# A change to a kernel

A Trainium2 kernel in raw Bass. Each change is traced through the code before it is run; then its result is given, and at the end why.

## The inputs

From the reference program:

~~~python
kernel_name = 'mk_prb_d1_jaxref_r8_f0496d'
_drawn_inputs = setup_inputs
def setup_inputs(seed: int=0):
    np.random.seed(seed)
    _w = jnp.asarray
    def _L0_attn_setup():
        import jax, jax.numpy as jnp
        import numpy as np
        import math
        NUM_HEADS = 16
        def get_slopes(n):
            def pow2(n):
                start = 2 ** (-2 ** (-(math.log2(n) - 3)))
                return [start * start ** i for i in range(n)]
            if math.log2(n).is_integer():
                return pow2(n)
            c = 2 ** math.floor(math.log2(n))
            return pow2(c) + get_slopes(2 * c)[0::2][:n - c]
        key = jax.random.key(seed)
        ks = jax.random.split(key, 5)
        B, T, C = (2, 256, 128)
        return {'x': jax.random.normal(ks[0], (B, T, C), dtype=jnp.float32), 'W_qkv': jax.random.normal(ks[1], (C, 3 * C), dtype=jnp.float32) * 0.02, 'b_qkv': jax.random.normal(ks[2], (3 * C,), dtype=jnp.float32) * 0.02, 'W_proj': jax.random.normal(ks[3], (C, C), dtype=jnp.float32) * 0.02, 'b_proj': jax.random.normal(ks[4], (C,), dtype=jnp.float32) * 0.02}
    _L0_attn_in = _L0_attn_setup()
    def _L0_ffn_setup():
        import jax, jax.numpy as jnp
        import numpy as np
        B, S, D_MODEL, D_FF, E, R, TOP_K = (4, 256, 128, 512, 8, 16, 2)
        key = jax.random.key(seed)
        ks = jax.random.split(key, 9)
        sd = 1.0 / np.sqrt(D_MODEL)
        return {'hidden_states': jax.random.normal(ks[0], (B, S, D_MODEL), jnp.float32), 'wi': jax.random.normal(ks[1], (D_FF, D_MODEL), jnp.float32) * sd, 'bi': jax.random.normal(ks[2], (D_FF,), jnp.float32) * 0.01, 'wo': jax.random.normal(ks[3], (D_MODEL, D_FF), jnp.float32) * (1.0 / np.sqrt(D_FF)), 'bo': jax.random.normal(ks[4], (D_MODEL,), jnp.float32) * 0.01, 'lora_A': jax.random.normal(ks[5], (E, R, D_MODEL), jnp.float32) * sd, 'lora_B': jax.random.normal(ks[6], (E, D_FF, R), jnp.float32) * 0.02, 'gate_w': jax.random.normal(ks[7], (E, D_MODEL), jnp.float32) * sd, 'gate_b': jax.random.normal(ks[8], (E,), jnp.float32) * 0.01}
    _L0_ffn_in = _L0_ffn_setup()
    _d = {'L0_attn_x': _L0_attn_in['x'], 'L0_attn_W_qkv': _L0_attn_in['W_qkv'], 'L0_attn_b_qkv': _L0_attn_in['b_qkv'], 'L0_attn_W_proj': _L0_attn_in['W_proj'], 'L0_attn_b_proj': _L0_attn_in['b_proj'], 'L0_ffn_wi': _L0_ffn_in['wi'], 'L0_ffn_bi': _L0_ffn_in['bi'], 'L0_ffn_wo': _L0_ffn_in['wo'], 'L0_ffn_bo': _L0_ffn_in['bo'], 'L0_ffn_lora_A': _L0_ffn_in['lora_A'], 'L0_ffn_lora_B': _L0_ffn_in['lora_B'], 'L0_ffn_gate_w': _L0_ffn_in['gate_w'], 'L0_ffn_gate_b': _L0_ffn_in['gate_b']}
    _x0 = _d['L0_attn_x']
    _d['L0_attn_x'] = jax.random.normal(jax.random.fold_in(jax.random.key(seed), 1), (4, 1024, 128), dtype=_x0.dtype)
    del _x0
    return _d
def setup_inputs(seed=0):
    import zlib
    import numpy as np
    out = dict(_drawn_inputs(seed))
    spreads = {}
    factors = {'L0_attn_W_qkv': 8.0,
     'L0_attn_b_qkv': 8.0,
     'L0_attn_W_proj': 8.0,
     'L0_attn_b_proj': 3.608,
     'L0_ffn_bi': 8.0,
     'L0_ffn_bo': 6.361,
     'L0_ffn_gate_b': 26.795}
    for name, (base, spread) in spreads.items():
        noise = np.random.default_rng([zlib.crc32(name.encode()), seed]).standard_normal(out[name].shape)
        drawn = base * np.exp(spread * noise) if base else spread * noise
        out[name] = jnp.asarray(drawn.astype(out[name].dtype))
    for name, factor in factors.items():
        out[name] = (out[name] * factor).astype(out[name].dtype)
    return out
~~~

## The kernel

This version passes the check below. Parts that the changes do not touch are left out, as marked.

~~~python
from contextlib import ExitStack
import numpy as np
import concourse.bass as bass
from concourse import mybir
F32 = mybir.dt.float32
BF16 = mybir.dt.bfloat16
ALU = mybir.AluOpType
ACT = mybir.ActivationFunctionType
AX_X = mybir.AxisListType.X
P = 128
B, T, C, H, D = 4, 1024, 128, 16, 8
E, R, F = 8, 16, 512
NT = T // P
TILES = B * NT
CT = 4
CHUNK = CT * P
CHUNKS = TILES // CT
PAIRS = H // 2
UNITS = B * PAIRS
COMBOS_Q = (0, 0, 1, 1, 0, 2)
COMBOS_K = (0, 1, 0, 1, 2, 0)
NC = len(COMBOS_Q)
QK = NC * D
MX = 3
BR = 12
MAIN = 2 * (QK + MX)
ALL = MAIN + 2 * BR
STEP = 32
RING = 3
PROBS = 8
LAG = 2
VP = 32
M_STEPS = 5
LOADS = 7
HALVES = 2 * NT * 2
EPS = 1e-5
SCALE = 1.0 / float(np.sqrt(D))
BV, BP, BO, GB = 0, C, 2 * C, 3 * C
BQ, BK, BI = 0, 1, 2
XV, XA, XG = 0, C, 2 * C
XW = 2 * C + E
FIRST_HALVES = [(v, a, j, h) for v, a in ((0, 0), (0, 1), (1, 0)) for j in range(NT) for h in range(2)]
FFN_STEPS = 3 * (F // P)
EARLY_HALVES = {CHUNKS - 2: [0] * 6 + [1] * (FFN_STEPS - 6) + [4] + [1] * CT,
                CHUNKS - 1: [0] * 2 + [2] * (FFN_STEPS - 2) + [4] + [2] * CT}
EARLY_SUM = sum(sum(v) for v in EARLY_HALVES.values())
def wait(eng, sem, value):
    if isinstance(value, int) and value <= 0:
        return
    eng.wait_ge(sem, value)
def chunks(body, eng, ends=1):
    for c in range(ends):
        body(c, c % 2)
    with eng.Fori(0, CHUNKS // 2 - ends) as t:
        for k in range(ends, ends + 2):
            body(t * 2 + k, k % 2)
    for c in range(CHUNKS - ends, CHUNKS):
        body(c, c % 2)
def build(nc, x, w_q, w_k, w_x, w_i, w_b, w_o, w_p, bias_rows, bias_cols, ident_in, iota_in,
          q_rows, k_rows, const_rows, factors, out):
    with ExitStack() as ctx:
        def sb(name, shape, dt=F32):
            return ctx.enter_context(nc.sbuf_tensor(name, shape, dt))
        def sem(name):
            return ctx.enter_context(nc.semaphore(name))
        q_parts = nc.dram_tensor("q_parts", (UNITS, 2, NC, D, T), BF16, kind="Internal").ap()
        k_parts = nc.dram_tensor("k_parts", (UNITS, 2, NC, D, T), BF16, kind="Internal").ap()
# ... lines 68 to 70 left out
        brow = sb("brow", [P, 3 * C + E])
        bcol = sb("bcol", [P, 6])
        ident = sb("ident", [P, P])
        ident_b = sb("ident_b", [P, P], BF16)
# ... lines 75 to 79 left out
        v_stage = sb("v_stage", [P, RING, NT, 2, VP])
        m_min = sb("m_min", [P, 2, NT])
        m_pad = sb("m_pad", [P, P], BF16)
        nought = sb("nought", [P, 2, NT])
        psum = ctx.enter_context(nc.psum_tensor("psum", [P, 8, 512], F32))
        k_blank = sem("k_stage_blank")
        v_zero = sem("v_stage_blank")
# ... lines 87 to 89 left out
        with ExitStack() as ph:
            def tmp(name, shape, dt=F32):
                return ph.enter_context(nc.sbuf_tensor(name, shape, dt))
# ... lines 93 to 121 left out
            W_LOADS = 11
            LN_STEPS = 6
            GROUPS = (slice(0, NT), slice(NT, TILES))
            def centre(dve, b):
                g = slice(b * NT, (b + 1) * NT)
                dve.wait_ge(s_x[b], 16)
                nc.vector.tensor_reduce(sums[:, g], acc[:, g, :], AX_X, ALU.add).then_inc(s_sum, 1)
                dve.wait_ge(s_sum, b + 1)
                nc.vector.tensor_scalar(mean[:, g], sums[:, g], 1.0 / C, None, ALU.mult).then_inc(s_mean, 1)
                dve.wait_ge(s_mean, b + 1)
                nc.vector.tensor_tensor(
                    xc[:, g, :], acc[:, g, :], mean[:, g].unsqueeze(2).to_broadcast([P, NT, C]),
                    ALU.subtract).then_inc(s_xc, 1)
            def square(act, b):
                act.wait_ge(s_xc, b + 1)
                for n in range(b * NT, (b + 1) * NT):
                    nc.scalar.activation(heads_out[:, n % NT, b * C:(b + 1) * C], xc[:, n, :], ACT.Square,
                                         accum_out=ssq[:, n:n + 1]).then_inc(s_ssq, 1)
            def variance(dve, k):
                g = GROUPS[k]
                dve.wait_ge(s_ssq, g.stop)
                nc.vector.tensor_scalar(var[:, g], ssq[:, g], 1.0 / C, EPS, ALU.mult, ALU.add).then_inc(s_chain, 1)
            def root_of(act, k):
                act.wait_ge(s_chain, LN_STEPS * k + 1)
                nc.scalar.activation(root[:, GROUPS[k]], var[:, GROUPS[k]], ACT.Sqrt).then_inc(s_root, 1)
            def refine(dve, k):
                g, done = GROUPS[k], LN_STEPS * k + 1
                dve.wait_ge(s_root, k + 1)
                nc.vector.reciprocal(rinv[:, g], root[:, g]).then_inc(s_chain, 1)
                dve.wait_ge(s_chain, done + 1)
                nc.vector.tensor_tensor(quo[:, g], var[:, g], rinv[:, g], ALU.mult).then_inc(s_chain, 1)
                dve.wait_ge(s_chain, done + 2)
                nc.vector.tensor_tensor(total[:, g], quo[:, g], root[:, g], ALU.add).then_inc(s_chain, 1)
                dve.wait_ge(s_chain, done + 3)
                nc.vector.tensor_scalar(root2[:, g], total[:, g], 0.5, None, ALU.mult).then_inc(s_chain, 1)
                dve.wait_ge(s_chain, done + 4)
                nc.vector.reciprocal(rstd[:, g], root2[:, g]).then_inc(s_chain, 1)
            def wait_norms(eng):
                eng.wait_ge(s_xc, B)
                eng.wait_ge(s_chain, LN_STEPS * len(GROUPS))
            norms = Steps()
            norms.centre, norms.square, norms.variance, norms.root_of = centre, square, variance, root_of
            norms.refine, norms.wait = refine, wait_norms
            with nc.Block() as block:
                x_v = x.rearrange("b (n p) d -> b p n d", p=P)
                @block.sync
                def _(sp):
                    for b in range(B):
                        sp.dma_start(acc[:, b * NT:(b + 1) * NT, :], x_v[b]).then_inc(s_x[b], 16)
                    for dst, src in ((wq, w_q), (wk, w_k), (wx, w_x), (wi, w_i), (wb, w_b), (wp, w_p),
                                     (brow, bias_rows), (bcol, bias_cols), (ident, ident_in)):
                        sp.dma_start(dst[:, :], src).then_inc(s_w, 16)
                    sp.dma_start(wo[:, :, :], w_o).then_inc(s_w, 16)
                    sp.dma_start(iota[:, :, :], iota_in).then_inc(s_w, 16)
                @block.gpsimd
                def _(pool):
                    nc.gpsimd.memset(k_stage[:, :, :, :, :], 0.0).then_inc(k_blank, 1)
                    nc.gpsimd.memset(v_stage[:, :, :, :, :], 0.0).then_inc(v_zero, 1)
                    pool.wait_ge(v_zero, 1)
                    nc.gpsimd.memset(v_stage[:, :, :, :, D:D + 1], 1.0).then_inc(v_zero, 1)
                    nc.gpsimd.memset(m_pad[:, :], 0.0).then_inc(v_zero, 1)
                    nc.gpsimd.memset(nought[:, :, :], 0.0).then_inc(v_zero, 1)
                    pool.wait_ge(v_zero, 4)
                @block.vector
                def _(dve):
                    centre(dve, 0)
                    variance(dve, 0)
                    refine(dve, 0)
                    dve.wait_ge(s_w, 16 * W_LOADS)
                    nc.vector.tensor_copy(ident_b[:, :], ident[:, :]).then_inc(s_const, 1)
                    nc.vector.tensor_scalar(bqs[:, :], bcol[:, BQ:BQ + 1], SCALE, None, ALU.mult).then_inc(s_const, 1)
                    nc.vector.tensor_scalar(bo2[:, :], brow[:, BO:BO + C], 2.0, None, ALU.mult).then_inc(s_const, 1)
                @block.scalar
                def _(act):
                    square(act, 0)
                    root_of(act, 0)
            phase1(nc, ph, sem, psum, acc, values, brow, bcol, ident, xc, wq, wk, wx, wi, wb, wo, iota,
                   bqs, bo2, rstd, norms, q_parts, k_parts, steps)
        phase2(nc, sem, psum, values, heads_out, ident, ident_b, k_stage, q_stage, v_stage, factor,
               acc, wp, out, steps)
class Steps:
    pass
def number(t, v):
    return t * RING + v
def slot_of(v):
    return v % RING
def fill(t, v):
    return t + (v // RING + 1)
def unit_steps(nc, sem, sb, psum, k_stage, q_stage, v_stage, factor, negmax, m_min, m_pad, nought, values, ident_b,
               k_blank, q_parts, k_parts, q_rows, k_rows, const_rows, factors):
    fixed = sem("fixed_rows_staged")
# ... lines 213 to 228 left out
    def products(a):
        return slice(a * QK, (a + 1) * QK)
    def most(a):
        return slice(2 * QK + a * MX, 2 * QK + (a + 1) * MX)
    def bias(a):
        return slice(MAIN + a * BR, MAIN + (a + 1) * BR)
    def stage_fixed(sp):
        sp.wait_ge(k_blank, 1)
        for slot in range(RING):
            for a in range(2):
                sp.dma_start(q_stage[bias(a), slot], q_bias).then_inc(fixed, 16)
                for form in range(2):
                    sp.dma_start(k_stage[most(a), slot, a, form], bits[0, 0:MX]).then_inc(fixed, 16)
    def stage(sp, t, v):
# ... lines 243 to 249 left out
        for a in range(2):
# ... lines 251 to 254 left out
            sp.dma_start(
                k_stage[bias(a), slot, a],
                k_bias[bass.ds(u % PAIRS, 1), a].rearrange("o r f t -> (o r) f t")).then_inc(staged[slot], 16)
    def max_half(pe, t, v, a, j, h, bank):
        u, slot = number(t, v), slot_of(v)
        if j == 0 and a == 0 and h == 0:
            pe.wait_ge(staged[slot], fill(t, v) * (LOADS * 16))
        if isinstance(u, int) and u == 0 and a == 0 and j == 0 and h == 0:
            pe.wait_ge(fixed, 16 * RING * 6)
        for s0, s1, form, rows in regions_by_keys(j, h):
            ins = nc.tensor.matmul(
                psum[:, bank, s0 - h * 512:s1 - h * 512],
                q_stage[0:rows, slot, j * P:(j + 1) * P],
                k_stage[0:rows, slot, a, form, s0:s1], start=True, stop=True)
        ins.then_inc(half_ready, 1)
    def first_half(pe, v, a, j, h, bank):
        wait(pe, half_used, v * HALVES + (a * NT + j) * 2 + h - 1)
        max_half(pe, 0, v, a, j, h, bank + h)
    def reduce_half(dve, t, v, a, j, h, bank):
        u, slot = number(t, v), slot_of(v)
        dve.wait_ge(half_ready, u * HALVES + (a * NT + j) * 2 + h + 1)
        nc.vector.tensor_reduce(negmax[:, slot, a, j, h:h + 1], psum[:, bank, :], AX_X, ALU.max,
                                negate=True).then_inc(half_used, 1)
        if a == 1 and j == NT - 1 and h == 1:
            dve.wait_ge(half_used, (u + 1) * HALVES)
            wait(dve, m_chain, u * M_STEPS)
            nc.vector.tensor_tensor(m_min[:, :, :], negmax[:, slot, :, :, 0], negmax[:, slot, :, :, 1],
                                    ALU.min).then_inc(m_ready, 1)
    def stage_maxima(sp, t, v):
        u, slot = number(t, v), slot_of(v)
        wait(sp, mt_copied, u + 1)
        sp.dma_start(q_stage[2 * QK:MAIN, slot, :], m_rows[:, :]).then_inc(m_staged[slot], 16)
    def stage_values(pool, t, v):
        u, slot = number(t, v), slot_of(v)
        wait(pool, pv_done, (u - RING + 1) * NT)
        nc.gpsimd.tensor_copy(
            v_stage[:, slot, :, :, 0:D].rearrange("p n a d -> p (n a) d"),
            values[:, bass.ds(u, 1)].rearrange("p o n a d -> p (o n a) d")).then_inc(v_staged, 1)
    def part_maxima(pool, t, v):
        u, slot = number(t, v), slot_of(v)
        k = [0]
        def link(ins):
            ins.then_inc(m_chain, 1)
            k[0] += 1
            wait(pool, m_chain, u * M_STEPS + k[0])
        wait(pool, m_ready, u + 1)
        wait(pool, mt_ready, u)
        link(nc.gpsimd.tensor_tensor(m_parts[:, :, 0], m_min[:, :, :], nought[:, :, :], ALU.add))
        link(nc.gpsimd.tensor_tensor(m_rest[:, 0], m_min[:, :, :], m_parts[:, :, 0], ALU.subtract))
        link(nc.gpsimd.tensor_tensor(m_parts[:, :, 1], m_rest[:, 0], nought[:, :, :], ALU.add))
        link(nc.gpsimd.tensor_tensor(m_rest[:, 1], m_rest[:, 0], m_parts[:, :, 1], ALU.subtract))
        link(nc.gpsimd.tensor_tensor(m_parts[:, :, 2], m_rest[:, 1], nought[:, :, :], ALU.add))
    def turn_maxima(pe, t, v, bank):
        u = number(t, v)
        pe.wait_ge(m_chain, (u + 1) * M_STEPS)
        nc.tensor.transpose(psum[:, bank].bitcast(BF16)[:, 0:P], m_pad[:, :],
                            ident_b[:, :]).then_inc(mt_ready, 1)
    def copy_maxima(act, t, v, bank):
        u = number(t, v)
        act.wait_ge(mt_ready, u + 1)
        if not (isinstance(t, int) and v == 0):
            act.wait_ge(m_staged[slot_of(v - 1)], fill(t, v - 1) * 16)
        nc.scalar.activation(m_rows[:, :], psum[:, bank].bitcast(BF16)[0:48, 0:P], ACT.Copy).then_inc(mt_copied, 1)
    steps = Steps()
    steps.stage_fixed, steps.stage, steps.stage_maxima, steps.stage_values = stage_fixed, stage, stage_maxima, stage_values
# ... lines 320 to 325 left out
def phase1(nc, ph, sem, psum, acc, values, brow, bcol, ident, xc, wq, wk, wx, wi, wb, wo, iota,
           bqs, bo2, rstd, norms, q_parts, k_parts, steps):
    def tmp(name, shape, dt=F32):
        return ph.enter_context(nc.sbuf_tensor(name, shape, dt))
    xn = tmp("xn", [P, 2, CT, C])
    xnT = tmp("xnT", [P, 2, CHUNK])
# ... lines 332 to 362 left out
    vx_ready = sem("vx_in_psum")
    vx_copied = sem("vx_copied")
    split = sem("split_chain")
    parts_out = [sem("q_parts_stored"), sem("k_parts_stored")]
# ... lines 367 to 369 left out
    mt_ready = sem("masked_t_in_psum")
    mt_copied = sem("masked_t_copied")
    in_ready = sem("inter_in_psum")
    in1_used = sem("first_relu")
    in2_used = sem("second_relu")
    hid_ready = sem("hidden_ready")
    y_ready = sem("ffn_in_psum")
    y_chain = sem("ffn_out_chain")
    NF = F // P
    SWAPPED, SHIFTED = 12, 14
    PICK = 18
    def beyond(c):
        return isinstance(c, int) and c >= CHUNKS
    def early(c):
        return isinstance(c, int) and c in EARLY_HALVES
    with nc.Block() as block:
        @block.gpsimd
        def _(pool):
            def norm(c, par):
                wait(pool, xt_ready, c - 1)
                if isinstance(c, int) and c == NT // CT:
                    norms.wait(pool)
                nc.gpsimd.tensor_tensor(
                    xn[:, par], xc[:, bass.ds(c * CT, CT), :],
                    rstd[:, bass.ds(c * CT, CT)].unsqueeze(2).to_broadcast([P, CT, C]), ALU.mult).then_inc(xn_ready, 1)
            def residual(c):
                nc.gpsimd.tensor_tensor(
                    acc[:, bass.ds(c * CT, CT), :], acc[:, bass.ds(c * CT, CT), :],
                    brow[:, BP:BP + C].unsqueeze(1).to_broadcast([P, CT, C]), ALU.add).then_inc(res_ready, 1)
            def mask(c, par):
                wait(pool, vx_copied, (c + 1) * CT)
                wait(pool, pick, c * PICK + SWAPPED)
                wait(pool, mt_ready, 2 * c)
                for j, sel in enumerate((hot[:, 0], swap[:, :])):
                    nc.gpsimd.tensor_tensor(
                        masked[:, j].rearrange("p n (e r) -> p (n e) r", r=R),
                        xa[:, par].rearrange("p n (e r) -> p (n e) r", r=R),
                        sel.rearrange("p n e -> p (n e)").unsqueeze(2).to_broadcast([P, CT * E, R]),
                        ALU.mult).then_inc(mask_ready, 1)
            def hidden(c, fs):
                for f in fs:
                    wait(pool, in2_used, c * NF + f + 1)
                    if f == 0:
                        wait(pool, y_ready, c)
                    nc.gpsimd.tensor_tensor(hid[:, f], relu[:, f % 2, 0], relu[:, f % 2, 1],
                                            ALU.add).then_inc(hid_ready, 1)
            norm(0, 0)
            norm(1, 1)
            mask(0, 0)
            def body(c, par):
                if not beyond(c + 2):
                    norm(c + 2, par)
                hidden(c, range(NF // 2))
                if not beyond(c + 1):
                    mask(c + 1, 1 - par)
                hidden(c, range(NF // 2, NF))
                residual(c)
            chunks(body, pool, 2)
            steps.stage_values(pool, 0, 0)
            steps.stage_values(pool, 0, 1)
            steps.part_maxima(pool, 0, 0)
        @block.tensor
        def _(pe):
            def turn_x(c, par):
                pe.wait_ge(xn_ready, c + 1)
                wait(pe, xt_copied, c)
                for n in range(CT):
                    last = nc.tensor.transpose(psum[:, 0, n * P:(n + 1) * P], xn[:, par, n], ident[:, :])
                last.then_inc(xt_ready, 1)
            def products(c, par):
                pe.wait_ge(xt_copied, c + 1)
                for j, w in enumerate((wq, wk)):
                    wait(pe, qk_copied, 2 * c + j - 1)
                    nc.tensor.matmul(psum[:, 1 + j, :], w[:, :], xnT[:, par], start=True, stop=True).then_inc(qk_ready, 1)
                if not (isinstance(c, int) and c < 2):
                    pe.wait_ge(mt_copied, 2 * c)
                for n in range(CT):
                    wait(pe, vx_copied, c * CT + n - 1)
                    nc.tensor.matmul(psum[:, 3 + n % 2, 0:XW], xnT[:, par, n * P:(n + 1) * P], wx[:, :],
                                     start=True, stop=True).then_inc(vx_ready, 1)
            def turn_masked(c):
                if isinstance(c, int) and c == 0:
                    pe.wait_ge(vx_copied, 2 * CT)
                for j in range(2):
                    pe.wait_ge(mask_ready, 2 * c + j + 1)
                    for n in range(CT):
                        last = nc.tensor.transpose(psum[:, 3 + j, n * P:(n + 1) * P], masked[:, j, n], ident[:, :])
                    last.then_inc(mt_ready, 1)
            halves = iter(FIRST_HALVES)
            taken = {c: iter(plan) for c, plan in EARLY_HALVES.items()}
            def maxima(c):
                if early(c):
                    for _ in range(next(taken[c])):
                        steps.first_half(pe, *next(halves), 0)
            def hidden(c, par):
                pe.wait_ge(mt_copied, 2 * c + 2)
                if isinstance(c, int) and c == CHUNKS - 2:
                    pe.wait_ge(qk_copied, 2 * CHUNKS)
                def first_expert(f):
                    wait(pe, in2_used, c * NF + f - 1)
                    fs = slice(f * P, (f + 1) * P)
                    nc.tensor.matmul(psum[:, 6 + f % 2, :], wi[:, fs], xnT[:, par], start=True, stop=False)
                    maxima(c)
                    nc.tensor.matmul(psum[:, 6 + f % 2, :], wb[:, fs], maskedT[:, 0], start=False,
                                     stop=True).then_inc(in_ready, 1)
                    maxima(c)
                def second_expert(f):
                    pe.wait_ge(in1_used, c * NF + f + 1)
                    fs = slice(f * P, (f + 1) * P)
                    nc.tensor.matmul(psum[:, 6 + f % 2, :], wb[:, fs], maskedT[:, 1], start=False, stop=True,
                                     skip_group_check=True).then_inc(in_ready, 1)
                    maxima(c)
                for f in range(0, NF, 2):
                    first_expert(f)
                    first_expert(f + 1)
                    second_expert(f)
                    second_expert(f + 1)
            def output(c):
                wait(pe, y_chain, 2 * c - 1)
                pe.wait_ge(hid_ready, (c + 1) * NF)
                for n in range(CT):
                    for f in range(NF):
                        last = nc.tensor.matmul(psum[:, 5, n * P:(n + 1) * P], hid[:, f, n * P:(n + 1) * P],
                                                wo[:, f], start=(f == 0), stop=(f == NF - 1))
                    maxima(c)
                last.then_inc(y_ready, 1)
            for c in range(2):
                turn_x(c, c)
                products(c, c)
            turn_masked(0)
            def body(c, par):
                hidden(c, par)
                if not beyond(c + 2):
                    turn_x(c + 2, par)
                if not beyond(c + 1):
                    turn_masked(c + 1)
                if not beyond(c + 2):
                    products(c + 2, par)
                maxima(c)
                output(c)
# ... lines 510 to 512 left out
        def _(act):
            def copy_x(c, par):
                act.wait_ge(xt_ready, c + 1)
                wait(act, in_ready, 2 * NF * (c - 1))
                nc.scalar.activation(xnT[:, par], psum[:, 0, :], ACT.Copy).then_inc(xt_copied, 1)
            def copy_qk(c, par):
                for j, (bias, scale) in enumerate(((bqs[:, :], SCALE), (bcol[:, BK:BK + 1], 1.0))):
                    act.wait_ge(qk_ready, 2 * c + j + 1)
                    wait(act, split, 10 * (c - 1) - 5 * (1 - j))
                    nc.scalar.activation(proj[:, par, j], psum[:, 1 + j, :], ACT.Identity, bias=bias,
                                         scale=scale).then_inc(qk_copied, 1)
            def gate(c):
                act.wait_ge(pick, c * PICK + SHIFTED)
                nc.scalar.activation(expd[:, :, :], shifted[:, :, :], ACT.Exp).then_inc(exps, 1)
                nc.scalar.activation(egap[:, :], gap[:, :], ACT.Exp).then_inc(exps, 1)
            def copy_masked(c):
                wait(act, in_ready, 2 * NF * c)
                for j in range(2):
                    act.wait_ge(mt_ready, 2 * c + j + 1)
                    nc.scalar.activation(maskedT[:, j], psum[:, 3 + j, :], ACT.Copy).then_inc(mt_copied, 1)
            def body(c, par):
                for f in range(0, NF, 2):
                    for k in range(2):
                        act.wait_ge(in_ready, 2 * (c * NF + f) + k + 1)
                        wait(act, hid_ready, c * NF + f + k - 1)
                        nc.scalar.activation(relu[:, k, 0], psum[:, 6 + k, :], ACT.Relu,
                                             bias=bcol[:, BI + f + k:BI + f + k + 1]).then_inc(in1_used, 1)
                    for k in range(2):
                        act.wait_ge(in_ready, 2 * (c * NF + f) + k + 3)
                        nc.scalar.activation(relu[:, k, 1], psum[:, 6 + k, :], ACT.Relu,
                                             bias=bcol[:, BI + f + k:BI + f + k + 1]).then_inc(in2_used, 1)
                    if f == 0 and not beyond(c + 1):
                        gate(c + 1)
                if not beyond(c + 2):
                    copy_x(c + 2, par)
                if not beyond(c + 1):
                    copy_masked(c + 1)
                if not beyond(c + 2):
                    copy_qk(c + 2, par)
            copy_x(0, 0)
            norms.square(act, 1)
            copy_qk(0, 0)
            norms.square(act, 2)
            copy_x(1, 1)
            norms.square(act, 3)
            norms.root_of(act, 1)
            copy_masked(0)
            gate(0)
            copy_qk(1, 1)
            chunks(body, act, 2)
            steps.copy_maxima(act, 0, 0, 2)
        @block.vector
        def _(dve):
            def copy_products(c, par):
                for n in range(CT):
                    dve.wait_ge(vx_ready, c * CT + n + 1)
                    bank = psum[:, 3 + n % 2]
                    nc.vector.tensor_tensor(
                        values[:, bass.ds((c // 2) * PAIRS, PAIRS), bass.ds((c % 2) * CT + n, 1)].rearrange(
                            "p u o a d -> p (u o) (a d)"),
                        bank[:, XV:XV + C].rearrange("p (u w) -> p u w", u=PAIRS),
                        brow[:, BV:BV + C].rearrange("p (u w) -> p u w", u=PAIRS), ALU.add)
                    nc.vector.tensor_tensor(logit[:, par, n], bank[:, XG:XG + E], brow[:, GB:GB + E], ALU.add)
                    if n == 0:
                        wait(dve, mask_ready, 2 * c - 2)
                    nc.vector.tensor_copy(xa[:, par, n], bank[:, XA:XA + C]).then_inc(vx_copied, 1)
            def split_qk(c, par):
                for j in range(2):
# ... lines 581 to 592 left out
            def wide(a):
                return a.unsqueeze(2).to_broadcast([P, CT, E])
            def linker(c, step):
                def link(ins):
                    ins.then_inc(pick, 1)
                    step[0] += 1
                    dve.wait_ge(pick, c * PICK + step[0])
                return link
            def choose(c, par):
                step = [0]
                link = linker(c, step)
                wait(dve, mask_ready, 2 * c)
                dve.wait_ge(vx_copied, CT * (c + 1))
                link(nc.vector.tensor_reduce(top[:, 0], logit[:, par], AX_X, ALU.max))
                source = logit[:, par]
                for j in range(2):
                    link(nc.vector.tensor_tensor(below[:, :, :], source, wide(top[:, j]), ALU.is_lt))
                    link(nc.vector.scalar_tensor_tensor(
                        cand[:, :, :].rearrange("p n e -> p (n e)"), below[:, :, :].rearrange("p n e -> p (n e)"),
                        float(E), iota[:, :, :].rearrange("p n e -> p (n e)"), ALU.mult, ALU.add))
                    link(nc.vector.tensor_reduce(first[:, j], cand[:, :, :], AX_X, ALU.min))
                    link(nc.vector.tensor_tensor(hot[:, j], iota[:, :, :], wide(first[:, j]), ALU.is_equal))
                    if j == 0:
                        link(nc.vector.scalar_tensor_tensor(
                            rest[:, :, :].rearrange("p n e -> p (n e)"), hot[:, 0].rearrange("p n e -> p (n e)"),
                            -3e38, logit[:, par].rearrange("p n e -> p (n e)"), ALU.mult, ALU.add))
                        link(nc.vector.tensor_reduce(top[:, 1], rest[:, :, :], AX_X, ALU.max))
                        source = rest[:, :, :]
                link(nc.vector.tensor_tensor(swap[:, :, :], hot[:, 1], hot[:, 0], ALU.subtract))
                assert step[0] == SWAPPED
                link(nc.vector.tensor_tensor(shifted[:, :, :], logit[:, par], wide(top[:, 0]), ALU.subtract))
                link(nc.vector.tensor_tensor(gap[:, :], top[:, 1], top[:, 0], ALU.subtract))
                assert step[0] == SHIFTED
            def gate_sum(c, par):
                step = [SHIFTED]
                link = linker(c, step)
                dve.wait_ge(exps, 2 * c + 2)
                wait(dve, y_chain, 2 * (c - 1))
                link(nc.vector.tensor_reduce(esum[:, :], expd[:, :, :], AX_X, ALU.add))
                link(nc.vector.reciprocal(einv[:, :], esum[:, :]))
                link(nc.vector.tensor_scalar(etop[:, :], egap[:, :], 1.0, None, ALU.add))
                link(nc.vector.tensor_tensor(vsum[:, par], etop[:, :], einv[:, :], ALU.mult))
                assert step[0] == PICK
            def add_output(c, par):
                wait(dve, y_chain, 2 * c)
                dve.wait_ge(y_ready, c + 1)
                nc.vector.tensor_tensor(outb[:, :, :], psum[:, 5, :].rearrange("p (n d) -> p n d", n=CT),
                                        bo2[:, :].unsqueeze(1).to_broadcast([P, CT, C]), ALU.add).then_inc(y_chain, 1)
                dve.wait_ge(y_chain, 2 * c + 1)
                dve.wait_ge(res_ready, c + 1)
                for n in range(CT):
                    tile = acc[:, bass.ds(c * CT + n, 1), :].rearrange("p o d -> p (o d)")
                    last = nc.vector.scalar_tensor_tensor(tile, outb[:, n], vsum[:, par, n:n + 1], tile,
                                                          ALU.mult, ALU.add)
                last.then_inc(y_chain, 1)
            for b in range(1, B):
                norms.centre(dve, b)
            copy_products(0, 0)
            choose(0, 0)
            norms.variance(dve, 1)
            copy_products(1, 1)
            norms.refine(dve, 1)
            split_qk(0, 0)
            gate_sum(0, 0)
            choose(1, 1)
            split_qk(1, 1)
            halves = iter(FIRST_HALVES)
            def body(c, par):
                if early(c):
                    for _ in range(sum(EARLY_HALVES[c])):
                        half = next(halves)
                        steps.reduce_half(dve, 0, *half, half[-1])
                if not beyond(c + 1):
                    gate_sum(c + 1, 1 - par)
                if not beyond(c + 2):
                    copy_products(c + 2, par)
                    choose(c + 2, par)
                    split_qk(c + 2, par)
                add_output(c, par)
            chunks(body, dve, 2)
            dve.wait_ge(y_chain, 2 * CHUNKS)
        @block.sync
        def _(sp):
            def store(c):
                for j, (dst, combos) in enumerate(((q_parts, COMBOS_Q), (k_parts, COMBOS_K))):
                    view = dst.rearrange("(b u) a c d t -> b c (u a) d t", b=B)
                    sp.wait_ge(split, 10 * c + 5 * j + 5)
                    for m, part in enumerate(combos):
                        sp.dma_start(
                            view[bass.ds(c // 2, 1), m, :, :, bass.ds((c % 2) * CHUNK, CHUNK)].rearrange(
                                "o g d t -> (o g) d t"),
                            parts[:, j, part]).then_inc(parts_out[j], 16)
            steps.stage_fixed(sp)
            first = NT // CT
            for c in range(first):
                store(c)
            for j in range(2):
                sp.wait_ge(parts_out[j], 16 * NC * first)
            steps.stage(sp, 0, 0)
            steps.stage(sp, 0, 1)
            with sp.Fori(0, CHUNKS - first) as c:
                store(c + first)
            for j in range(2):
                sp.wait_ge(parts_out[j], 16 * NC * CHUNKS)
            steps.stage_maxima(sp, 0, 0)
def phase2(nc, sem, psum, values, heads_out, ident, ident_b, k_stage, q_stage, v_stage, factor,
           acc, wp, out, steps):
    with ExitStack() as ph:
        def tmp(name, shape, dt=F32):
            return ph.enter_context(nc.sbuf_tensor(name, shape, dt))
# ... lines 703 to 721 left out
        EARLY = CHUNKS - NT // CT
        TURN_BANK = [4] * (EARLY + 1) + [0]
        OUT_BANK = [5] * (EARLY + 1) + [1]
        TILE_STEPS = 2 * NT
        y_ps = psum[:, 6]
        IN_TURN = (7, 4, 5)
        TURNS = HALVES + 2
        Y_STEP, M_STEP = 4, 6
        Y_TURN, M_TURN = 4 * (Y_STEP + 1), 4 * (M_STEP + 1) + 1
        LAST_TURN = (UNITS - 1 + Y_TURN) % len(IN_TURN)
        def bank_of(v, turn):
            return IN_TURN[(v + turn) % len(IN_TURN)]
        def half_turn(i, k):
            n = 4 * i + k
            return n + (n >= Y_TURN) + (n + 1 >= M_TURN)
        def half_of(t, v, i, k):
            j, h = 2 * (i % CT) + k // 2, k % 2
            if i < CT:
                return None if beyond(t, v + 1) else (t, v + 1, 1, j, h)
            return None if beyond(t, v + 2) else (t, v + 2, 0, j, h)
        def beyond(t, v):
            return isinstance(t, int) and v >= UNITS
        def final(t, v):
            return isinstance(t, int) and v == UNITS - 1
        def units(body, eng):
            body(0, 0)
            body(0, 1)
            with eng.Fori(0, (UNITS - 5) // RING) as t:
                for v in range(2, RING + 2):
                    body(t, v)
            for v in range(UNITS - 3, UNITS):
                body(0, v)
        with nc.Block() as block:
            @block.sync
            def _(sp):
                def body(t, v):
                    if not beyond(t, v + 2):
                        steps.stage(sp, t, v + 2)
                    if not beyond(t, v + 1):
                        steps.stage_maxima(sp, t, v + 1)
                units(body, sp)
                for c in range(CHUNKS):
                    sp.wait_ge(out_added, c + 1)
                    sp.dma_start(out.rearrange("b (n p) d -> p (b n) d", p=P)[:, c * CT:(c + 1) * CT, :],
                                 acc[:, c * CT:(c + 1) * CT, :]).then_inc(stored, 16)
                sp.wait_ge(stored, 16 * CHUNKS)
            @block.gpsimd
            def _(pool):
                def norm_y(t, v):
                    u = number(t, v)
                    pool.wait_ge(y_inverse, u + 1)
                    for a in range(2):
                        nc.gpsimd.tensor_tensor(
                            heads_out[:, :, bass.ds(u * 2 * D + a * D, D)].rearrange("p (c q) d -> p c q d", c=2),
                            y_turned[:, :, 2 * a:2 * a + 2, 0:D].rearrange("p q c d -> p c q d"),
                            y_inv[:, :, 2 * a:2 * a + 2].rearrange("p q c -> p c q").unsqueeze(3).to_broadcast(
                                [P, 2, CT, D]), ALU.mult).then_inc(y_done, 1)
                def body(t, v):
                    u, slot = number(t, v), slot_of(v)
                    for i in range(NT):
                        c = i // CT
                        wait(pool, e_ready, u * TILE_STEPS + 2 * i + c + 1)
                        tile = probs[:, (2 * i + c) % PROBS, :, (i % CT) * P:(i % CT + 1) * P]
                        nc.gpsimd.tensor_tensor(
                            tile, tile,
                            factor[:, slot],
                            ALU.mult).then_inc(d_ready, 1)
                        if i == 1 and not beyond(t, v + 2):
                            steps.stage_values(pool, t, v + 2)
                        if i == NT // 2 and not beyond(t, v + 1):
                            steps.part_maxima(pool, t, v + 1)
                        if i == 5 and not (isinstance(t, int) and v == 0):
                            norm_y(t, v - 1)
                units(body, pool)
                norm_y(0, UNITS - 1)
            @block.tensor
            def _(pe):
# ... lines 799 to 826 left out
                def wait_turn(t, v, turn):
# ... lines 828 to 841 left out
                    else:
                        n = prev - (prev > Y_TURN) - (prev > M_TURN)
                        wait(pe, steps.half_used, HALVES * (pu + 1) + 16 + n + 1)
                def turn_y(t, v, bank):
                    u = number(t, v)
                    pe.wait_ge(y_copied, u + 1)
                    for q in range(CT):
                        ins = nc.tensor.transpose(psum[:, bank, q * P:(q + 1) * P], y_cols[:, q * P:(q + 1) * P], ident[:, :])
                    ins.then_inc(yt_ready, 1)
# ... lines 851 to 863 left out
                def project(c):
                    pe.wait_ge(turn_copied, c + 1)
                    wait(pe, out_added, c)
                    for n in range(CT):
                        ins = nc.tensor.matmul(psum[:, OUT_BANK[c], n * P:(n + 1) * P],
                                               turned[:, c % 2, n * P:(n + 1) * P], wp[:, :], start=True, stop=True)
                    ins.then_inc(out_ready, 1)
# ... lines 871 to 873 left out
                def body(t, v):
                    start = isinstance(t, int) and v == 0
                    for i in range(NT):
                        def max_part(k):
                            half = half_of(t, v, i, k)
                            if half is not None:
                                wait_turn(t, v, half_turn(i, k))
                                steps.max_half(pe, *half, bank_of(v, half_turn(i, k)))
                        max_part(0)
                        if i >= LAG:
                            weigh(t, v, i - LAG)
                        elif not start:
                            weigh(t, v - 1, NT + i - LAG)
                        max_part(1)
                        scores(t, v, i, 0, 0)
                        scores(t, v, i, 0, 1)
                        max_part(2)
                        scores(t, v, i, 1, 0)
                        scores(t, v, i, 1, 1)
                        max_part(3)
                        if i == Y_STEP and not start:
                            wait_turn(t, v, Y_TURN)
                            turn_y(t, v - 1, bank_of(v, Y_TURN))
                        if i == M_STEP and not beyond(t, v + 1):
                            wait_turn(t, v, M_TURN)
                            steps.turn_maxima(pe, t, v + 1, bank_of(v, M_TURN))
                        if final(t, v):
                            if 1 <= i <= EARLY:
                                project(i - 1)
                            if i < EARLY:
                                turn_heads(i)
# ... lines 905 to 914 left out
            def _(act):
                def copy_y(t, v):
                    u = number(t, v)
                    act.wait_ge(pv_done, (u + 1) * NT)
                    wait(act, yt_ready, u)
                    nc.scalar.activation(y_cols[:, :], y_ps, ACT.Copy).then_inc(y_copied, 1)
                def copy_yt(t, v, bank):
                    u = number(t, v)
                    act.wait_ge(yt_ready, u + 1)
                    wait(act, y_done, 2 * u)
                    nc.scalar.activation(y_turned[:, :, :, :].rearrange("p q g w -> p (q g) w"),
                                         psum[:, bank].rearrange("p (g w) -> p g w", w=VP)[:, :, 0:D + 1],
                                         ACT.Copy).then_inc(yt_copied, 1)
                def body(t, v):
                    u = number(t, v)
                    for i in range(NT):
                        for c in range(2):
                            n = 2 * i + c
                            act.wait_ge(s_ready, u * TILE_STEPS + n + 1)
                            wait(act, pv_done, u * NT + i + 1 - PROBS // 2)
                            nc.scalar.activation(
                                probs[:, n % PROBS], psum[:, 2 * c:2 * c + 2, :], ACT.Exp).then_inc(e_ready, 1)
                            if n == 1 and not (isinstance(t, int) and v == 0):
                                copy_y(t, v - 1)
                        if i == Y_STEP and not (isinstance(t, int) and v == 0):
                            copy_yt(t, v - 1, bank_of(v, Y_TURN))
                        if i == M_STEP and not beyond(t, v + 1):
                            steps.copy_maxima(act, t, v + 1, bank_of(v, M_TURN))
                units(body, act)
                copy_y(0, UNITS - 1)
                copy_yt(0, UNITS - 1, IN_TURN[LAST_TURN])
                act.wait_ge(turn_ready, EARLY + 1)
                nc.scalar.activation(turned[:, EARLY % 2], psum[:, TURN_BANK[EARLY]], ACT.Copy).then_inc(turn_copied, 1)
            @block.vector
            def _(dve):
                def invert_sums(t, v):
                    u = number(t, v)
                    wait(dve, y_done, 2 * u)
                    dve.wait_ge(yt_copied, u + 1)
                    nc.vector.reciprocal(y_inv[:, :, :], y_turned[:, :, :, D]).then_inc(y_inverse, 1)
                def copy_turned(c):
                    dve.wait_ge(turn_ready, c + 1)
                    wait(dve, out_ready, c - 1)
                    nc.vector.tensor_copy(turned[:, c % 2], psum[:, TURN_BANK[c]]).then_inc(turn_copied, 1)
                def add_projection(c):
                    dve.wait_ge(out_ready, c + 1)
                    tiles = acc[:, c * CT:(c + 1) * CT, :].rearrange("p n d -> p (n d)")
                    nc.vector.tensor_tensor(tiles, psum[:, OUT_BANK[c]], tiles, ALU.add).then_inc(out_added, 1)
                for half in FIRST_HALVES[EARLY_SUM:]:
                    steps.reduce_half(dve, 0, *half, 4 + half[-1])
                def body(t, v):
                    for i in range(NT):
                        for k in range(4):
                            if half_of(t, v, i, k) is not None:
                                steps.reduce_half(dve, *half_of(t, v, i, k), bank_of(v, half_turn(i, k)))
                        if i == 5 and not (isinstance(t, int) and v == 0):
                            invert_sums(t, v - 1)
                        if final(t, v):
                            if 1 <= i <= EARLY:
                                add_projection(i - 1)
                            if i < EARLY:
                                copy_turned(i)
                units(body, dve)
                invert_sums(0, UNITS - 1)
                copy_turned(EARLY + 1)
                add_projection(EARLY)
                add_projection(EARLY + 1)
def regions_by_keys(j, h):
    lo, hi = h * 512, h * 512 + 512
    spans = ((0, j * P, 1, ALL), (j * P, (j + 1) * P, 0, ALL), ((j + 1) * P, T, 0, MAIN))
    return [(max(lo, s0), min(hi, s1), form, rows) for s0, s1, form, rows in spans if max(lo, s0) < min(hi, s1)]
def regions_by_queries(i, c):
    lo, hi = c * 512, c * 512 + 512
    spans = ((0, i * P, 0, MAIN), (i * P, (i + 1) * P, 0, ALL), ((i + 1) * P, T, 1, ALL))
    return [(max(lo, t0), min(hi, t1), form, rows) for t0, t1, form, rows in spans if max(lo, t0) < min(hi, t1)]
def rounded(v):
    bits = np.asarray(v, np.float32).view(np.uint32)
    return ((bits + 0x7FFF + ((bits >> 16) & 1)) & 0xFFFF0000).astype(np.uint32).view(np.float32)
def constants():
    def parts3(v):
        v = np.asarray(v, np.float32)
        a = rounded(v)
        b = rounded(v - a)
        return a, b, rounded(v - a - b)
    def bits(v):
        return (rounded(v).view(np.uint32) >> 16).astype(np.uint16)
# ... lines 1001 to 1030 left out
def kernel(L0_attn_x, L0_attn_W_qkv, L0_attn_b_qkv, L0_attn_W_proj, L0_attn_b_proj, L0_ffn_wi, L0_ffn_bi,
# ... lines 1032 to 1052 left out
    for name, a in laid.items():
        a = np.ascontiguousarray(a)
        arrays[f"in_{name}"] = a
        args[name] = nc.dram_tensor(f"in_{name}", a.shape, mybir.dt.from_np(a.dtype), kind="ExternalInput").ap()
    args["out"] = nc.dram_tensor("out", (B, T, C), F32, kind="ExternalOutput").ap()
# ... lines 1058 to 1061 left out
~~~

## The check

Each version is built for the chip and then run in the instruction-level simulator with its race detector on. The run must end, and the outputs must be finite and agree with the reference within bounds. A version can fail by a data race, a semaphore race, a deadlock, NaN or inf, wrong values, a read of memory that it has not written, or a refusal by the build. The simulator fills memory that was never written with NaN and refuses most reads of bytes that still belong to an earlier tile. The race detector takes semaphore waits and drains, with what follows from them, as order. Queue order serves between TensorE's matmuls and transposes, except in the row-tile case below; on another engine it does not order a compute instruction's write after an earlier compute instruction's read, whatever the distance. It also counts as data races, when nothing orders them, two engines on one PSUM bank and 32-partition quadrant, reads included; two matmuls from different row tiles of one tiling mode into one bank and quadrant; and two Pool instructions in which different Q7 cores both read or both write the same 16 partitions, the cores being counted from each operand's start partition. A wait on an engine's compute instruction covers its earlier compute instructions. Most reads of SBUF or PSUM bytes last written under another tensor's name are refused, padding included.

## Change 1, to the kernel above

~~~diff
--- before.py
+++ after.py
@@ -159,7 +159,25 @@
             def wait_norms(eng):
                 eng.wait_ge(s_xc, B)
                 eng.wait_ge(s_chain, LN_STEPS * len(GROUPS))
+            def make_constants(dve):
+                dve.wait_ge(s_w, 16 * W_LOADS)
+                nc.vector.tensor_scalar(bqs[:, :], bcol[:, BQ:BQ + 1], SCALE, None, ALU.mult).then_inc(s_const, 1)
+                nc.vector.tensor_copy(ident_b[:, :], ident[:, :]).then_inc(s_const, 1)
+                nc.vector.tensor_scalar(bo2[:, :], brow[:, BO:BO + C], 2.0, None, ALU.mult).then_inc(s_const, 1)
+            def wait_weights(eng):
+                eng.wait_ge(s_w, 16 * W_LOADS)
+            def wait_constants(eng):
+                eng.wait_ge(s_const, 3)
+            def blank_values(pool):
+                nc.gpsimd.memset(v_stage[:, :, :, :, :], 0.0).then_inc(v_zero, 1)
+                pool.wait_ge(v_zero, 1)
+                nc.gpsimd.memset(v_stage[:, :, :, :, D:D + 1], 1.0).then_inc(v_zero, 1)
+                nc.gpsimd.memset(m_pad[:, :], 0.0).then_inc(v_zero, 1)
+                nc.gpsimd.memset(nought[:, :, :], 0.0).then_inc(v_zero, 1)
+                pool.wait_ge(v_zero, 4)
             norms = Steps()
+            norms.blank_values = blank_values
+            norms.make_constants, norms.wait_weights, norms.wait_constants = make_constants, wait_weights, wait_constants
             norms.centre, norms.square, norms.variance, norms.root_of = centre, square, variance, root_of
             norms.refine, norms.wait = refine, wait_norms
             with nc.Block() as block:
@@ -176,21 +194,11 @@
                 @block.gpsimd
                 def _(pool):
                     nc.gpsimd.memset(k_stage[:, :, :, :, :], 0.0).then_inc(k_blank, 1)
-                    nc.gpsimd.memset(v_stage[:, :, :, :, :], 0.0).then_inc(v_zero, 1)
-                    pool.wait_ge(v_zero, 1)
-                    nc.gpsimd.memset(v_stage[:, :, :, :, D:D + 1], 1.0).then_inc(v_zero, 1)
-                    nc.gpsimd.memset(m_pad[:, :], 0.0).then_inc(v_zero, 1)
-                    nc.gpsimd.memset(nought[:, :, :], 0.0).then_inc(v_zero, 1)
-                    pool.wait_ge(v_zero, 4)
                 @block.vector
                 def _(dve):
                     centre(dve, 0)
                     variance(dve, 0)
                     refine(dve, 0)
-                    dve.wait_ge(s_w, 16 * W_LOADS)
-                    nc.vector.tensor_copy(ident_b[:, :], ident[:, :]).then_inc(s_const, 1)
-                    nc.vector.tensor_scalar(bqs[:, :], bcol[:, BQ:BQ + 1], SCALE, None, ALU.mult).then_inc(s_const, 1)
-                    nc.vector.tensor_scalar(bo2[:, :], brow[:, BO:BO + C], 2.0, None, ALU.mult).then_inc(s_const, 1)
                 @block.scalar
                 def _(act):
                     square(act, 0)
@@ -376,6 +384,7 @@
     y_ready = sem("ffn_in_psum")
     y_chain = sem("ffn_out_chain")
     NF = F // P
+    VX_BANKS = (3, 4, 0, 3)
     SWAPPED, SHIFTED = 12, 14
     PICK = 18
     def beyond(c):
@@ -413,8 +422,10 @@
                         wait(pool, y_ready, c)
                     nc.gpsimd.tensor_tensor(hid[:, f], relu[:, f % 2, 0], relu[:, f % 2, 1],
                                             ALU.add).then_inc(hid_ready, 1)
+            norms.wait_weights(pool)
             norm(0, 0)
             norm(1, 1)
+            norms.blank_values(pool)
             mask(0, 0)
             def body(c, par):
                 if not beyond(c + 2):
@@ -433,6 +444,7 @@
             def turn_x(c, par):
                 pe.wait_ge(xn_ready, c + 1)
                 wait(pe, xt_copied, c)
+                wait(pe, vx_copied, (c - 1) * CT + 3)
                 for n in range(CT):
                     last = nc.tensor.transpose(psum[:, 0, n * P:(n + 1) * P], xn[:, par, n], ident[:, :])
                 last.then_inc(xt_ready, 1)
@@ -444,8 +456,9 @@
                 if not (isinstance(c, int) and c < 2):
                     pe.wait_ge(mt_copied, 2 * c)
                 for n in range(CT):
-                    wait(pe, vx_copied, c * CT + n - 1)
-                    nc.tensor.matmul(psum[:, 3 + n % 2, 0:XW], xnT[:, par, n * P:(n + 1) * P], wx[:, :],
+                    if n != 2:
+                        wait(pe, vx_copied, c * CT + n // 3)
+                    nc.tensor.matmul(psum[:, VX_BANKS[n], 0:XW], xnT[:, par, n * P:(n + 1) * P], wx[:, :],
                                      start=True, stop=True).then_inc(vx_ready, 1)
             def turn_masked(c):
                 if isinstance(c, int) and c == 0:
@@ -464,6 +477,7 @@
             def hidden(c, par):
                 pe.wait_ge(mt_copied, 2 * c + 2)
                 if isinstance(c, int) and c == CHUNKS - 2:
+                    pe.wait_ge(vx_copied, CT * CHUNKS)
                     pe.wait_ge(qk_copied, 2 * CHUNKS)
                 def first_expert(f):
                     wait(pe, in2_used, c * NF + f - 1)
@@ -493,6 +507,8 @@
                                                 wo[:, f], start=(f == 0), stop=(f == NF - 1))
                     maxima(c)
                 last.then_inc(y_ready, 1)
+            norms.wait_weights(pe)
+            norms.wait_constants(pe)
             for c in range(2):
                 turn_x(c, c)
                 products(c, c)
@@ -551,6 +567,7 @@
                     copy_qk(c + 2, par)
             copy_x(0, 0)
             norms.square(act, 1)
+            norms.wait_constants(act)
             copy_qk(0, 0)
             norms.square(act, 2)
             copy_x(1, 1)
@@ -566,7 +583,7 @@
             def copy_products(c, par):
                 for n in range(CT):
                     dve.wait_ge(vx_ready, c * CT + n + 1)
-                    bank = psum[:, 3 + n % 2]
+                    bank = psum[:, VX_BANKS[n]]
                     nc.vector.tensor_tensor(
                         values[:, bass.ds((c // 2) * PAIRS, PAIRS), bass.ds((c % 2) * CT + n, 1)].rearrange(
                             "p u o a d -> p (u o) (a d)"),
@@ -645,7 +662,10 @@
                     last = nc.vector.scalar_tensor_tensor(tile, outb[:, n], vsum[:, par, n:n + 1], tile,
                                                           ALU.mult, ALU.add)
                 last.then_inc(y_chain, 1)
-            for b in range(1, B):
+            norms.centre(dve, 1)
+            norms.make_constants(dve)
+            norms.wait_constants(dve)
+            for b in range(2, B):
                 norms.centre(dve, b)
             copy_products(0, 0)
             choose(0, 0)
~~~

### Trace

**Step 1. Hunks in order.**
- Build helpers: adds `make_constants` (DVE, waits `s_w` 176, three `s_const` incs, bqs now first), `wait_weights`, `wait_constants` (`s_const` 3) and `blank_values` (v_stage, m_pad, nought on Pool, `v_zero` 1 to 4), all hung on `norms`.
- First Block: Pool keeps only the k_stage memset. The DVE loses the `s_w` wait and the three constant instructions.
- phase1: `VX_BANKS = (3, 4, 0, 3)`.
- Pool: `wait_weights`, norm 0, norm 1, `blank_values`, mask 0.
- PE `turn_x`: new wait `vx_copied >= (c-1)*4+3`.
- PE `products`: banks from VX_BANKS, wait `c*4 + n//3`, none at n = 2.
- PE `hidden(6)`: new wait `vx_copied >= 32`.
- PE prologue: waits for weights and constants.
- ACT: `wait_constants` before `copy_qk(0, 0)`.
- DVE `copy_products`: same bank tuple. DVE prologue: centre 1, constants, then centre 2 and 3.

**Step 2. Who still orders the weight DMAs?** The old DVE wait in the first Block ordered all engines at its end. Now each reader needs its own order. The loads number nine in the tuple plus wo and iota, which is 11, so 176 is the full total and no partial count is used.
- PE reads ident, wq, wk, wx, wi, wb, wo and later wp and ident_b: `norms.wait_weights(pe)` and `norms.wait_constants(pe)` precede `turn_x(0, 0)`.
- Pool reads brow in `residual`: `norms.wait_weights(pool)` is its first line.
- DVE reads bcol, brow, ident and iota: `dve.wait_ge(s_w, 16 * W_LOADS)` opens `make_constants`, ahead of `copy_products(0, 0)`. The centre(1) before it reads acc only, under `s_x[1]`.
- ACT reads bqs and bcol first in `copy_qk(0, 0)`: `s_const` 3 follows DVE instructions issued after the `s_w` wait, so bcol is ordered through that chain. Earlier ACT work, `copy_x(0)` and `square(1)`, reads psum bank 0 and xc, no weight.

Closed for all four engines. Phase 2 may reuse the weight bytes, but those waits precede phase 1's Block end.

**Step 3. Constants.** bqs is read by ACT after `s_const` 3. bo2 is read by DVE in `add_output` after `norms.wait_constants(dve)`. ident_b is read in `turn_maxima` on PE, after `wait_constants(pe)`. Swapping the first two instructions does not matter, because every wait asks for all three.

**Step 4. Moved memsets.** Does anything touch v_stage, m_pad or nought before the new place? The printed readers and writers are `stage_values` and `part_maxima` on Pool, which come after `chunks(body, pool, 2)`. `turn_maxima` on PE waits `m_chain >= 5`, produced by Pool after the memsets.
Inside `blank_values`, v_zero reaches 1 after the full v_stage memset, and the ones column is written after `pool.wait_ge(v_zero, 1)`. Three further incs reach 4, and `pool.wait_ge(v_zero, 4)` orders all before `mask(0, 0)`. Every operand starts at partition 0, so each Q7 core keeps its own partitions. The view behind `m_parts` is in unit_steps' left-out lines. The memset of k_stage stays, and SP still waits on `k_blank` in `stage_fixed`. Closed.

**Step 5. Bank 0, chunk 0.** PE transposes x into bank 0, and ACT `copy_x(0)` reads it, then incs xt_copied to 1. `products(0)` starts with `pe.wait_ge(xt_copied, c + 1)`, so the n = 2 matmul, though it has no wait of its own, follows the ACT read. The DVE reads bank 0 after vx_ready 3 and incs vx_copied to 3 on the last of its three reads of that bank. `turn_x(1)` waits (1-1)*4+3 = 3. So the transposes follow the DVE read, and ACT's `copy_x(1)` follows those transposes. No two engines meet in bank 0.

**Step 6. Banks 3 and 4 in one chunk.** n = 0 waits c*4, which means the previous chunk is fully read, including its n = 3 in bank 3. n = 1 (bank 4) waits c*4 as well. n = 3 reuses bank 3, whose n = 0 read gives vx_copied c*4+1; the wait is c*4 + 3//3 = c*4+1. Exact. While the DVE reads bank 4 or 0, PE writes bank 3, a different bank.

**Step 7. Masked transposes in banks 3 and 4.** `turn_masked(0)` waits vx_copied 8, so chunk 1's n = 3 read of bank 3 is over. For `turn_masked(c+1)` the mask_ready wait implies `vx_copied >= (c+2)*4` on Pool. `products(c)` for c >= 2 waits mt_copied 2c, so ACT has finished both copies. The new bank order leaves both arguments intact.

**Step 8. Middle and last trips.** In the Fori, c runs 2 to 5. With c = 3, `turn_x(5)` waits 4*4+3 = 19, which is chunk 4's n = 2. With c = 5, `turn_x(7)` waits 27, chunk 6's n = 2, and `products(7)` ends with vx_copied waits 28 and 29. Then early maxima write banks 0 and 1 during chunk 6. Could one overwrite chunk 7's n = 2 result in bank 0 before DVE reads it? `hidden(6)` now waits `vx_copied` 4*8 = 32, beside qk_copied 16 for banks 1 and 2. Closed by that added line.

**Step 9. Deadlock in the prologue.** DVE: centre 1 (`s_x[1]`), constants (`s_w`), centre 2, 3, `copy_products(0)`. None needs PE until vx_ready. PE: constants, `turn_x(0)` needs xn_ready 1, which Pool gives after `s_w`. `products(0)` needs ACT `copy_x(0)`, ACT's first instruction. `turn_x(1)` needs vx_copied 3; the DVE supplies it without asking for anything from ACT beyond copy_x.
Then `copy_x(1)`, `square(3)`, s_ssq 32 and `variance(1)` follow; before them the DVE has only `choose(0)`, with mask_ready 0. `products(1)` needs qk_copied 1 and 2 from `copy_qk(0, 0)`, which waits s_const 3 only. `copy_products(1)` gives vx_copied 8, `mask(0)` gives mask_ready, and `gate(0)`, which ACT issues after `copy_masked(0)`, feeds `gate_sum(0)`. `root_of(1)` waits s_chain 7, supplied by `variance(1)`. No cycle.

**Step 10. Deadlock in the loop.** PE body(1) reaches `turn_x(3)`, waiting vx_copied 11. That is the DVE's body(0) copy of chunk 2, which needs gate(1) from ACT body(0), mask_ready 2, and vx_ready from PE body(0). All come earlier. In general `turn_x(c+3)` in PE body(c+1) waits for the DVE's body(c). Before it the DVE needs `add_output(c-1)`, fed by `output(c-1)` in PE body(c-1). For `hidden(6)`, vx_copied 32 comes from DVE body(5), whose own needs include exps from `gate(6)` in ACT body(5), mask_ready 12 and vx_ready 32 from `products(7)` in PE body(5), all independent of PE body(6). The DVE's early reduces start only in body(6). No cycle. split_qk's body is partly left out, but it follows the copy of its own chunk and its printed order has not moved.

**Step 11. Accumulation and shapes.** The n = 2 matmul writes 264 fp32 columns, within a 512-column bank, with `start=True, stop=True`. The Trainium skill's PSUM page says a first matmul clears the whole bank's bits for the written quadrants. No group is open in bank 0 then: the transposes were already copied, and the later maxima each start their own. The bank 3 reuse at n = 3 is also a lone group. Values are unchanged, since PE and DVE index the same tuple.

**Step 12. Weighing.** No fault was found. The riskiest new access is the n = 2 matmul into bank 0 with no wait of its own. It is held by the xt_copied wait before it, the new `turn_x` wait after it, and the `vx_copied` 32 wait before the early maxima. The dispersed weight waits cover every engine. The forecast is that this version passes, with residual risk in left-out lines.

Verdict before the run: it passes the check (chance of passing: 91 in 100).

### Result

The version passed the check.

## Why change 1 passed

A near version failed with a data race:

~~~text
PsumBankConflict: PSUM bank conflict (core 0): PE WRITE(psum) and the earlier DVE READ(psum) both use PSUM bank 0, partitions 0-31, and nothing orders them: the earlier instruction is DVE instruction #341 and engine PE is only synchronized with DVE instructions through #335.
Prior Instruction I-1972 : DVE TensorCopy out=[dt.float32@xa_set+768:[[1024, 128], [1, 128]]] in=[dt.float32@psum_set+128:[[4096, 128], [1, 128]]]  update:S[vx_copied]++1
[cut]
~~~

From that version to this one:

~~~diff
--- before.py
+++ after.py
@@ -478,4 +478,5 @@
                 pe.wait_ge(mt_copied, 2 * c + 2)
                 if isinstance(c, int) and c == CHUNKS - 2:
+                    pe.wait_ge(vx_copied, CT * CHUNKS)
                     pe.wait_ge(qk_copied, 2 * CHUNKS)
                 def first_expert(f):
~~~

The easiest place to break is the hand-over of bank 0 from chunk 7's third product, `VX_BANKS[2]`, to the first early maximum. Earlier chunks are guarded by `wait(pe, vx_copied, (c - 1) * CT + 3)` in `turn_x`, but no `turn_x` follows chunk 7. Here `pe.wait_ge(vx_copied, CT * CHUNKS)` asks for 32 in `hidden(6)`.

The near version lacks only that line. Its message names a DVE copy to `xa_set+768`: 768 = 512 + 256, so parity 1, n = 2, likely chunk 7. Each n issues three DVE instructions, so #341 is n = 2 and #335 is n = 0. That matches PE's last wait in `products(7)`, 7*4 + 1 = 29; the read of n = 2 is counted at 31.

The PE write is likely half (0, 0, 0, 0), the seventh call of `maxima(6)`, in `first_expert(2)`. `half_used` gives no wait there, and the `in2_used` wait of 25 is met before ACT issues `gate(7)`, which would have depended on the DVE's `choose(7)`. `qk_copied` 16 reaches back, with the `pick` wait of `gate(6)` before it on ACT, only to the DVE's `choose(6)`, chunk 6. In the kernel before the change the products used banks 3 and 4, so bank 0 needed no such wait.

The rule, one PSUM bank and quadrant for two engines unordered, comes from the message and the check; the PSUM page calls it a hardware error.

The trace in hindsight. Step 8 decided it: it asked about chunk 7's n = 2 result in bank 0 and closed it with the added wait for 32, the very line the near version lacks. It had also named 28 and 29 as the last `vx_copied` waits of `products(7)`, though it did not say that nothing else takes PE past 29 before the first early half.

Step 9 has one false phrase: `copy_qk(0, 0)`, "which waits s_const 3 only". It also waits `qk_ready` 1 and 2, which `products(0)` supplies before its `vx` matmuls, so the absence of a cycle stands.

The pass settles the doubts of steps 4 and 10 about the left-out `m_parts` view and `split_qk` body, for the simulator.

To carry over. When a change lends a PSUM bank to a new product, find the next writer of that bank after the last trip as well as inside the loop, and count which semaphore value that writer has already waited for.
